# A change to a kernel

A Trainium2 kernel in raw Bass. Each change is traced through the code before it is run; then its result is given, and at the end why.

## The inputs

From the reference program:

~~~python
kernel_name = 'mk_hybrid_d1_jaxref_r4_f16a58'
~~~

The reference program's inputs, by name, type and shape:

~~~text
L0_attn_a_x: float32 [1, 2048, 512]
L0_attn_a_Wq: float32 [384, 512]
L0_attn_a_Wk: float32 [384, 512]
L0_attn_a_Wv: float32 [768, 512]
L0_attn_a_Wa: float32 [6, 512]
L0_attn_a_Wb: float32 [6, 512]
L0_attn_a_A_log: float32 [6]
L0_attn_a_dt_bias: float32 [6]
L0_attn_a_conv_q_w: float32 [384, 1, 4]
L0_attn_a_conv_k_w: float32 [384, 1, 4]
L0_attn_a_conv_v_w: float32 [768, 1, 4]
L0_attn_a_Wg: float32 [768, 512]
L0_attn_a_norm_w: float32 [128]
L0_attn_a_Wo: float32 [512, 768]
L0_attn_b_nu_log: float32 [64]
L0_attn_b_theta_log: float32 [64]
L0_attn_b_B_re: float32 [64, 512]
L0_attn_b_B_im: float32 [64, 512]
L0_attn_b_C_re: float32 [512, 64]
L0_attn_b_C_im: float32 [512, 64]
L0_attn_b_D: float32 [512]
L0_ffn_gate_w: float32 [32, 512]
L0_ffn_gate_bias: float32 [32]
L0_ffn_w1: float32 [32, 512, 256]
L0_ffn_w2: float32 [32, 256, 512]
L0_ffn_w3: float32 [32, 512, 256]
L0_ffn_shared_gate: float32 [512, 512]
L0_ffn_shared_up: float32 [512, 512]
L0_ffn_shared_down: float32 [512, 512]
~~~

## The kernel

This version passes the check below. Parts that the changes do not touch are left out, as marked.

~~~python
from contextlib import ExitStack
import numpy as np
import concourse.bass as bass
from concourse import mybir
F32 = mybir.dt.float32
F32R = mybir.dt.float32r
U32 = mybir.dt.uint32
ALU = mybir.AluOpType
ACT = mybir.ActivationFunctionType
AX = mybir.AxisListType
T = 2048
D = 512
NT = 16
H = 6
DK = 64
E = 32
TB = 256
NB = T // TB
# ... lines 19 to 23 left out
C_BONE = C_MASK + 6 * 128
C_IOTA = C_BONE + 2
C_SGN = C_IOTA + 128
C_U = C_SGN + 2
C_L = C_U + 16
C_TOK = C_L + 16
# ... lines 30 to 36 stand in the diff
    s, t = r[:, None], r[None, :]
    c[:, C_ID:C_ID + 128] = s == t
    c[:, C_TRI:C_TRI + 128] = s <= t
# ... lines 40 to 47 left out
    c[:, C_IOTA:C_IOTA + 128] = np.arange(128)
    c[:, C_TOK:C_TOK + 16] = s + 128 * np.arange(16) - 2 * T
# ... lines 50 to 53 left out
    c[:, C_U:C_U + 16] = j > i
    c[:, C_L:C_L + 16] = j < i
# ... lines 56 to 59 left out
    def at(self, name, i):
        return self.sem, self.by * (i * len(self.names) + self.names.index(name) + 1) if i >= 0 else 0
    def did(self, name, i):
        self.n += self.by
        assert (self.sem, self.n) == self.at(name, i), (name, i)
        return self.sem, self.by
# ... lines 66 to 69 left out
        self.engine, self.seen = engine, {}
    def wait_ge(self, sem, value):
        if value > self.seen.get(sem, 0):
            self.engine.wait_ge(sem, value)
            self.seen[sem] = value
def program(nc, a, out):
    ctx = ExitStack()
    with ctx:
# ... lines 78 to 81 left out
        def steps(name, what, by=1):
            return Steps(sem(name), what, by)
        def sb(name, shape, dt=F32, c=ctx):
            return c.enter_context(nc.sbuf_tensor(name, shape, dt))
        PS = ctx.enter_context(nc.psum_tensor("PS", [128, 8, 512], F32))
        X = sb("X", [128, NT, D])
        CON = sb("CON", [128, C_N])
        ones = sb("ones", [128, 128])
        ident = CON[:, C_ID:C_ID + 128]
        triu = CON[:, C_TRI:C_TRI + 128]
        stri = CON[:, C_STRI:C_STRI + 128]
# ... lines 93 to 98 left out
        c2 = sb("c2", [128, 4])
        tabs = nc.dram_tensor("rot", [2, 128, T], F32, kind="Internal").ap()
        xnd = nc.dram_tensor("moe_in", [T, D], F32, kind="Internal").ap()
        yd = nc.dram_tensor("moe_out", [T, D], F32, kind="Internal").ap()
# ... lines 103 to 145 left out
        S = sb("S", [128, 2, 3, 128], c=att)
        o = sb("o", [128, H, 128], c=att)
        gs = sb("gs", [128, H, 128], c=att)
# ... lines 149 to 230 left out
        def pe_attention(e, w):
# ... lines 232 to 251 left out
            def proj(B, half, b):
# ... lines 253 to 273 left out
                if half == 1 and b == 4:
                    w.wait_ge(*A_NRM.at("sq", B))
                    w.wait_ge(*bank7[0])
                    for j in range(6):
                        for cl in range(2):
                            o0 = cl * 12 + (j // 3) * 6 + j % 3
# ... lines 280 to 323 left out
            def solve(ch, b):
                for gr in range(2):
                    b0, b1 = ((0, 1), (2, 1))[gr]
                    pb, pr = PS[:, b0, 0:384], PS[:, b1, 0:384]
# ... lines 328 to 368 left out
            def outp(ch, b):
                s2, f2, q3, x3, cs = ch % 3, ch % 2, ch // 2 % 3, ch // 2 % 3, span(ch)
# ... lines 371 to 436 left out
        def act_attention(e, w):
# ... lines 438 to 511 left out
            def solve(ch, b):
                for gr in range(2):
                    b0, b1 = ((0, 1), (2, 1))[gr]
                    pb, pr = PS[:, b0, 0:384], PS[:, b1, 0:384]
# ... lines 516 to 584 left out
        def dve_attention(e, w):
# ... lines 586 to 795 left out
            def tables(s, b):
# ... lines 797 to 803 left out
                    e.tensor_tensor(col(3), col(2), col(2), ALU.mult).then_inc(*V_TAB.did("m1", 0))
                    w.wait_ge(*V_TAB.at("m1", 0))
                    e.tensor_scalar(col(3), col(3), -1.0, 1.0, ALU.mult, ALU.add).then_inc(*V_TAB.did("m2", 0))
                    w.wait_ge(*V_TAB.at("m2", 0))
                    e.tensor_scalar(col(3), col(3), 0.0, None, ALU.max).then_inc(*V_TAB.did("m3", 0))
                if s == 0 and b == 2:
                    w.wait_ge(*A_TAB.at("sq", 0))
                    e.tensor_tensor(col(4), col(3), CON[:, C_SGN:C_SGN + 1], ALU.mult).then_inc(*V_TAB.did("c4", 0))
                    e.tensor_scalar(c2[:, 2:3], c2[:, 2:3], 0.15915494309189535, None, ALU.mult).then_inc(*V_TAB.did("t1", 0))
                    w.wait_ge(*V_TAB.at("t1", 0))
                    e.tensor_scalar(c2[:, 3:4], c2[:, 2:3], MAGIC, -MAGIC, ALU.add, ALU.add).then_inc(*V_TAB.did("t2", 0))
                    w.wait_ge(*V_TAB.at("t2", 0))
                    e.tensor_tensor(c2[:, 2:3], c2[:, 2:3], c2[:, 3:4], ALU.subtract).then_inc(*V_TAB.did("t3", 0))
                    w.wait_ge(*V_TAB.at("t3", 0))
                    e.tensor_scalar(c2[:, 3:4], c2[:, 2:3], 4096.0, None, ALU.mult).then_inc(*V_TAB.did("t4", 0))
                    w.wait_ge(*V_TAB.at("t4", 0))
                    e.tensor_scalar(c2[:, 3:4], c2[:, 3:4], MAGIC, -MAGIC, ALU.add, ALU.add).then_inc(*V_TAB.did("t5", 0))
                    w.wait_ge(*V_TAB.at("t5", 0))
                    e.tensor_scalar(col(5), c2[:, 3:4], 1.0 / 4096, None, ALU.mult).then_inc(*V_TAB.did("t6", 0))
                    w.wait_ge(*V_TAB.at("t6", 0))
                    e.tensor_tensor(col(6), c2[:, 2:3], col(5), ALU.subtract).then_inc(*V_TAB.did("u", 0))
# ... lines 825 to 832 left out
                if n < 4 and b == 9:
# ... lines 834 to 841 left out
                    wrap("w2", "w3", n)
                if n < 4 and b == 12:
                    w.wait_ge(*A_ROT.at("s1", n))
# ... lines 845 to 848 left out
        def pool_attention(e, w):
            e.memset(ones[:, :], 1.0).then_inc(*G_INI.did("ones", 0))
# ... lines 851 to 872 left out
            def prep(ch, b):
                if b == 4:
# ... lines 875 to 877 left out
                    e.tensor_tensor(kd[:, ch % 2, :, :, :], kh[:, :, :, :], dG[:, ch, :].rearrange("p (g j) -> p j g", g=2).unsqueeze(3).to_broadcast([128, 3, 2, DK]), ALU.mult).then_inc(*G_PREP.did("kd", ch))
# ... lines 879 to 904 left out
        XNT = sb("XNT", [128, 4, T])
        GW = sb("GW", [128, 4, E])
        GB = sb("GB", [128, E])
        SW = sb("SW", [128, 3, 4, D])
        W13 = sb("W13", [128, NW, 4, 512])
# ... lines 910 to 916 stand in the diff
        xr = ring[:, 0:2 * T].rearrange("p (s k n) -> p s k n", s=2, k=4)
# ... lines 918 to 953 stand in the diff
        eth = sb("eth", [128, 2, 256], c=exp)
        hT = sb("hT", [128, 2, 2, 128], c=exp)
        OB = sb("OB", [128, NOB, D], c=exp)
        exp.close()
# ... lines 958 to 961 left out
        d_gw, d_gb = sem("d_gw"), sem("d_gb")
# ... lines 963 to 968 left out
        d_acc = steps("d_acc", "out", 16)
# ... lines 970 to 974 left out
        P_NX = steps("p_nx", "xt")
        A_NX = steps("a_nx", "xt")
        P_LG = steps("p_lg", "lg")
        P_SH = steps("p_sh", "h0 h1 h2 h3 d0 d1 d2 d3")
# ... lines 979 to 989 stand in the diff
        V_EX = steps("v_ex", "g h")
        V_LI = steps("v_li", "c0 c1 d")
        V_FR = steps("v_fr", "st ag")
        V_FN = steps("v_fn", "re nm")
        A_FS, A_FX, A_FT = steps("a_fs", "sd"), steps("a_fx", "xl"), steps("a_ft", "xt")
        P_FR = steps("p_fr", "xt")
        P_BK = steps("p_bk", "u0 u1 y0 y1 y2 y3")
        V_BK = steps("v_bk", "u0 u1 r g p " + " ".join(f"x{j} s{j} a{j}" for j in range(4)))
        G_BK = steps("g_bk", "p")
        def mixture_beats(m, var, norm, shared, gate, front, back):
# ... lines 1000 to 1004 left out
            piece = 0
            for s in range(4) if m == 0 else range(6):
                n = s - 2 * m
                for b in range(12):
# ... lines 1009 to 1022 left out
                        if n == 1 and b < 5:
                            norm(m, 12 + b)
                    if n >= 1 and b == 0:
# ... lines 1026 to 1039 stand in the diff
                if x + 2 < E:
                    turn(m, x + 2)
                if 0 <= x + 1 < E:
# ... lines 1043 to 1045 left out
        def experts_done(w, m):
            w.wait_ge(*A_OB.at("ob", m * E + E - 1))
            w.wait_ge(*P_DN.at("d", m * E + E - 1))
            w.wait_ge(*V_EX.at("h", m * E + E - 1))
            w.wait_ge(*d_acc.at("out", m * E + E - 1))
        def recurrence_done(w):
            w.wait_ge(*P_BK.at("y3", 3))
            w.wait_ge(*V_BK.at("a3", 3))
            w.wait_ge(*G_BK.at("p", 3))
        def sp_mixture(e, w, m):
            def load(y):
                s, x = y % NW, y % E
                e.dma_start(W13[:, s, :, :], w13v[x]).then_inc(*d_w13[s].did("in", y // NW))
                e.dma_start(W2[:, s, :, :], w2v[x]).then_inc(*d_w2[s].did("in", y // NW))
# ... lines 1060 to 1063 left out
                    e.dma_start(xnd[i * 128:i * 128 + 128, :], XN[:, q % NXN, :]).then_inc(*d_xn[q % NXN].did("out", q // NXN))
            def shared(r, b):
                for tl in ((0, 1) if b == 11 else (2, 3) if b == 12 else ()):
# ... lines 1067 to 1074 stand in the diff
                        load(m * E + x)
            def down(m, x):
# ... lines 1077 to 1079 left out
            if m == 0:
                attention_done(w)
                e.dma_start(GW[:, :, :], a["gw"].rearrange("(c p) n -> p c n", p=128)).then_inc(d_gw, 16)
                e.dma_start(GB[:, :], a["gb"]).then_inc(d_gb, 16)
                for j, n in enumerate(("sg", "su", "sd")):
                    e.dma_start(SW[:, j, :, :], a[n].rearrange("(c p) n -> p c n", p=128)).then_inc(d_sw[j], 16)
            else:
                experts_done(w, 0)
                for j in range(2):
                    e.dma_start(BW[:, j, :, :], a[("bt", "btsw")[j]].rearrange("(c p) n -> p c n", p=128)).then_inc(d_bw, 16)
                for j in range(2):
                    e.dma_start(CWt[:, j, :], a[("ct", "ctsw")[j]]).then_inc(d_ct, 16)
                e.dma_start(DD[:, :], a["dvec"]).then_inc(d_dd, 16)
                for n in range(4):
                    e.dma_start(X[:, 4 * n:4 * n + 4, :], yd[512 * n:512 * n + 512, :].rearrange("(i p) n -> p i n", p=128)).then_inc(d_xi[n], 16)
# ... lines 1095 to 1098 left out
            mixture_beats(m, idle, norm, shared, gate, idle, idle)
            expert_beats(m, idle, idle, down)
        def pe_mixture(e, w, m):
            bank0 = [A_BT.at("bt", m * E - 2)]
            def norm(m, i):
                if i < NT:
                    q = NT * m + i
                    w.wait_ge(*V_NX.at("xn", q))
                    w.wait_ge(*bank0[0])
                    for k in range(4):
                        ins = e.transpose(cols(PS[:, 0, :], k), cols(XN[:, q % NXN, :], k), ident)
                    ins.then_inc(*P_NX.did("xt", q))
                    bank0[0] = A_NX.at("xt", q)
                if i > 0:
                    i = i - 1
                    w.wait_ge(d_gw, 16)
# ... lines 1115 to 1122 stand in the diff
                if b < 8:
                    f, j = b // 2, b % 2
                    bank = 4 + 2 * (f % 2) + j
                    w.wait_ge(d_sw[j], 16)
                    w.wait_ge(*A_NX.at("xt", 4 * r + 3))
                    if f < 2:
                        w.wait_ge(*V_SH.at(f"x{2 * f + j}", r - 1))
                        if n == 0 and f == 0 and m:
                            w.wait_ge(*A_OB.at("ob", m * E - 2 + j))
                    else:
                        w.wait_ge(*V_SH.at(f"h{f - 2}", r))
                    for k in range(4):
                        ins = e.matmul(PS[:, bank, :], SW[:, j, k, f * 128:f * 128 + 128], XNT[:, k, n * 512:n * 512 + 512], start=k == 0, stop=k == 3)
                    if j == 1:
                        ins.then_inc(*P_SH.did(f"h{f}", r))
                for tl, fs in {8: ((0, (0, 1, 2)),), 9: ((1, (0, 1, 2)),), 10: ((0, (3,)), (1, (3,)), (2, (0, 1, 2, 3))), 11: ((3, (0, 1, 2, 3)),)}.get(b, ()):
                    w.wait_ge(d_sw[2], 16)
                    w.wait_ge(*V_SH.at(f"h{2 + tl // 2}", r))
                    for f in fs:
                        w.wait_ge(*V_SH.at(f"h{f}", r))
# ... lines 1143 to 1161 stand in the diff
                for k in range(4):
                    ins = e.transpose(cols(PS[:, 0, :], k), cols(xl[:, i % 4, :], k), ident)
                ins.then_inc(*P_FR.did("xt", i))
                bank0[0] = A_FT.at("xt", i)
            def back(n, b):
                u = n % 2
                if b < 2:
                    w.wait_ge(d_bw, 32)
                    w.wait_ge(*A_FT.at("xt", 4 * n + 3))
                    if n == 0:
                        w.wait_ge(*(A_BT.at("bt", E - 1), V_EX.at("h", E - 1))[b])
                    else:
                        w.wait_ge(*V_BK.at(f"x{2 + b}", n - 1))
                    for k in range(4):
                        ins = e.matmul(PS[:, 1 + 2 * b, :], BW[:, b, k, :], xr[:, u, k, :], start=k == 0, stop=k == 3)
                    ins.then_inc(*P_BK.did(f"u{b}", n))
                if 3 <= b < 7:
# ... lines 1179 to 1181 left out
                    w.wait_ge(*V_BK.at(f"x{j - 2}" if j > 1 else "p", n))
                    w.wait_ge(*G_BK.at("p", n))
                    for k in range(4):
                        y = PS[:, bank, k * 128:k * 128 + 128]
                        e.matmul(y, xr[:, u, k, lt], dD[:, k, :], start=True, stop=False)
                        e.matmul(y, pr[:, 0, lt], CWt[:, 0, k * 128:k * 128 + 128], start=False, stop=False)
                        ins = e.matmul(y, pr[:, 1, lt], CWt[:, 1, k * 128:k * 128 + 128], start=False, stop=True)
                    ins.then_inc(*P_BK.did(f"y{j}", n))
            def turn(m, x):
# ... lines 1191 to 1194 left out
                if x == 1 and m:
                    recurrence_done(w)
# ... lines 1197 to 1199 left out
            def hidden(m, x):
                y = m * E + x
# ... lines 1202 to 1208 stand in the diff
                        ins = e.matmul(PS[:, bank, f * 128:f * 128 + 128], W13[:, y % NW, k, f * 128:f * 128 + 128], BT[:, x % 2, k, :], start=k == 0, stop=k == 3)
                ins.then_inc(*P_HI.did("h", y))
            def down(m, x):
                y = m * E + x
                w.wait_ge(*V_EX.at("h", y))
                w.wait_ge(*d_w2[y % NW].at("in", y // NW))
                w.wait_ge(*A_OB.at("ob", y - 2))
                w.wait_ge(*V_SH.at("x3", 4 * m + 3))
                for k in range(2):
                    ins = e.matmul(PS[:, 4 + x % 2, :], hT[:, x % 2, k, :], W2[:, y % NW, k, :], start=k == 0, stop=k == 1)
# ... lines 1219 to 1221 left out
            mixture_beats(m, idle, norm, shared, gate, front, back)
            expert_beats(m, turn, hidden, down)
        def act_mixture(e, w, m):
            def norm(m, i):
                if i < NT:
                    w.wait_ge(*P_NX.at("xt", NT * m + i))
                    w.wait_ge(*P_SH.at("h3", 4 * m - 1))
                    w.wait_ge(*P_LG.at("lg", NT * m - 1))
                    e.activation(XNT[:, :, i * 128:i * 128 + 128], PS[:, 0, :].rearrange("p (k n) -> p k n", k=4), ACT.Copy).then_inc(*A_NX.did("xt", NT * m + i))
            def shared(r, b):
                if b < 8 and b % 2 == 1:
                    f = b // 2
# ... lines 1234 to 1245 stand in the diff
                    w.wait_ge(*G_INI.at("eps", 0))
                    e.activation(rstd[:, i:i + 1], bmv[:, i, 1:2], ACT.Sqrt, bias=eps[:, :]).then_inc(*A_FS.did("sd", i))
# ... lines 1248 to 1253 left out
                w.wait_ge(*P_FR.at("xt", i - 4))
                e.activation(xl[:, i % 4, :], X[:, i, :], ACT.Identity, bias=nmr[:, i:i + 1], scale=rstd[:, i:i + 1]).then_inc(*A_FX.did("xl", i))
                w.wait_ge(*P_FR.at("xt", i))
                w.wait_ge(*P_BK.at("y3", i // 4 - 2))
                e.activation(xr[:, i // 4 % 2, :, i % 4 * 128:i % 4 * 128 + 128], PS[:, 0, :].rearrange("p (k n) -> p k n", k=4), ACT.Copy).then_inc(*A_FT.did("xt", i))
# ... lines 1259 to 1263 left out
            def hidden(m, x):
                y = m * E + x
                w.wait_ge(*P_HI.at("h", y))
                w.wait_ge(*V_EX.at("h", y - 2))
                e.activation(eth[:, x % 2, :], PS[:, 2 + x % 2, 0:256], ACT.Tanh, scale=0.5).then_inc(*A_TH.did("th", y))
            def down(m, x):
                y = m * E + x
                w.wait_ge(*P_DN.at("d", y))
                w.wait_ge(*d_acc.at("out", y - NOB))
                e.activation(OB[:, y % NOB, :], PS[:, 4 + x % 2, :], ACT.Copy, scale=wslot[:, x:x + 1]).then_inc(*A_OB.did("ob", y))
            if m == 0:
                attention_done(w)
            mixture_beats(m, idle, norm, shared, gate, front, idle)
            expert_beats(m, turn, hidden, down)
        def dve_mixture(e, w, m):
            def col(j):
                return LS[:, j:j + 1]
            def var(m, n):
                ii = slice(4 * n, 4 * n + 4)
                w.wait_ge(*(V_BK.at("a3", n) if m else V_OUT.at("ag", NT - 1)))
                w.wait_ge(*A_FX.at("xl", 4 * n + 3 if m else -1))
                e.tensor_scalar(rstd[:, ii], bmv[:, ii, 1], 1e-5, None, ALU.add).then_inc(*V_NV.did("var", 4 * m + n))
            def norm(m, i):
                if i < NT:
                    q = NT * m + i
                    w.wait_ge(*G_NV.at("rstd", q // 4))
                    w.wait_ge(*P_NX.at("xt", q - NXN))
                    w.wait_ge(*d_xn[q % NXN].at("out", q // NXN - 1))
                    e.tensor_scalar(XN[:, q % NXN, :], X[:, i, :], bmv[:, i, 0:1], rstd[:, i:i + 1], ALU.subtract, ALU.mult).then_inc(*V_NX.did("xn", q))
            def shared(r, b):
# ... lines 1294 to 1301 left out
                for tl in ((0, 1) if b == 11 else (2, 3) if b == 12 else ()):
                    i = 4 * (r % 4) + tl
# ... lines 1304 to 1418 stand in the diff
                    w.wait_ge(*V_NX.at("xn", NT - 1))
                    e.bn_stats(bst[:, i, :], X[:, i, :]).then_inc(*V_FR.did("st", i))
                    w.wait_ge(*V_FR.at("st", i))
                    e.bn_aggr(bmv[:, i, :], bst[:, i, :]).then_inc(*V_FR.did("ag", i))
                if i == 0:
                    experts_done(w, 0)
                    w.wait_ge(d_ct, 32)
                    e.tensor_scalar(CWt[:, 0, :], CWt[:, 0, :], CON[:, C_SGN:C_SGN + 1], None, ALU.mult).then_inc(*V_LI.did("c0", 0))
                    e.tensor_scalar(CWt[:, 1, :], CWt[:, 1, :], -1.0, None, ALU.mult).then_inc(*V_LI.did("c1", 0))
# ... lines 1428 to 1435 left out
                e.reciprocal(rstd[:, i:i + 1], rstd[:, i:i + 1]).then_inc(*V_FN.did("re", i))
                w.wait_ge(*V_FN.at("re", i))
                e.scalar_tensor_tensor(nmr[:, i:i + 1], bmv[:, i, 0:1], -1.0, rstd[:, i:i + 1], ALU.mult, ALU.mult).then_inc(*V_FN.did("nm", i))
            def back(n, b):
                u, ns = n % 2, slice(n * 512, n * 512 + 512)
                if b in (1, 2):
# ... lines 1442 to 1444 left out
                    w.wait_ge(*V_BK.at("r", n - 1))
                    e.scalar_tensor_tensor(bu[:, j, :], PS[:, 1 + 2 * j, :], col(3 + j), (Ct, St)[j][:, ns], ALU.mult, ALU.mult).then_inc(*V_BK.did(f"u{j}", n))
                if b == 2:
                    w.wait_ge(*V_BK.at("u1", n))
                    w.wait_ge(*V_BK.at("g", n - 1))
                    e.tensor_tensor(rr[:, :], bu[:, 0, :], bu[:, 1, :], ALU.add).then_inc(*V_BK.did("r", n))
                    w.wait_ge(*V_BK.at("r", n))
                    w.wait_ge(*V_BK.at("p", n - 2))
                    w.wait_ge(*G_BK.at("p", n - 2))
                    init = 0.0 if n == 0 else gst[:, 1 - u, 511:512]
                    e.tensor_tensor_scan(gst[:, u, :], col(2).to_broadcast([128, 512]), rr[:, :], init, ALU.mult, ALU.add).then_inc(*V_BK.did("g", n))
                    w.wait_ge(*V_BK.at("g", n))
                    w.wait_ge(*P_BK.at("y3", n - 1))
                    e.tensor_tensor(pr[:, 0, :], gst[:, u, :], Ct[:, ns], ALU.mult).then_inc(*V_BK.did("p", n))
                if 4 <= b < 8:
# ... lines 1460 to 1463 left out
                    e.tensor_tensor(X[:, i, :], X[:, i, :], PS[:, 1 + 2 * (j % 2), :], ALU.add).then_inc(*V_BK.did(f"x{j}", n))
                    w.wait_ge(*V_BK.at(f"x{j}", n))
                    e.bn_stats(bst[:, i, :], X[:, i, :]).then_inc(*V_BK.did(f"s{j}", n))
                    w.wait_ge(*V_BK.at(f"s{j}", n))
                    e.bn_aggr(bmv[:, i, :], bst[:, i, :]).then_inc(*V_BK.did(f"a{j}", n))
            def hidden(m, x):
# ... lines 1470 to 1472 left out
                e.scalar_tensor_tensor(s, s, 1.0, PS[:, bank, 0:256], ALU.add, ALU.mult).then_inc(*V_EX.did("g", y))
                w.wait_ge(*V_EX.at("g", y))
                w.wait_ge(*P_DN.at("d", y - 2))
                e.tensor_tensor(hT[:, x % 2, :, :].rearrange("p k n -> p (k n)"), s, PS[:, bank, 256:512], ALU.mult).then_inc(*V_EX.did("h", y))
            if m == 0:
                attention_done(w)
            mixture_beats(m, var, norm, shared, gate, front, back)
            expert_beats(m, idle, hidden, idle)
        def pool_mixture(e, w, m):
# ... lines 1482 to 1485 left out
            def back(n, b):
                if b == 2:
                    w.wait_ge(*V_BK.at("g", n))
                    w.wait_ge(*P_BK.at("y3", n - 1))
                    e.tensor_tensor(pr[:, 1, :], gst[:, n % 2, :], St[:, n * 512:n * 512 + 512], ALU.mult).then_inc(*G_BK.did("p", n))
            def gather(m, x):
                y = m * E + x
                w.wait_ge(*P_TU.at("t", y - NBF))
                e.indirect_dma_start(
                    out=Bf[:, y % NBF, :], out_offset=None, in_=xnd, in_offset=bass.IndirectOffsetOnAxis(ap=slot[:, x:x + 1], axis=0),
# ... lines 1496 to 1502 stand in the diff
                        w.wait_ge(*d_xn[s].at("out", 4 * m + 3))
                    for y in range(NBF):
# ... lines 1505 to 1507 left out
            def down(m, x):
                y = m * E + x
                w.wait_ge(*A_OB.at("ob", y))
                w.wait_ge(*d_base.at("out", NT * m + NT - 1))
                w.wait_ge(*d_acc.at("out", y - 1))
                e.indirect_dma_start(
                    out=ymix[m], out_offset=bass.IndirectOffsetOnAxis(ap=slot[:, x:x + 1], axis=0), in_=OB[:, y % NOB, :], in_offset=None,
                    bounds_check=T - 1, oob_is_err=False, compute_op=ALU.add).then_inc(*d_acc.did("out", y))
# ... lines 1516 to 1521 left out
        def _(e):
# ... lines 1523 to 1527 left out
            w.wait_ge(*d_acc.at("out", 2 * E - 1))
        @block.scalar
        def _(e):
# ... lines 1531 to 1535 left out
        def _(e):
# ... lines 1537 to 1541 left out
        def _(e):
# ... lines 1543 to 1547 left out
        def _(e):
# ... lines 1549 to 1552 left out
def layout(i):
# ... lines 1554 to 1563 left out
    br, bi, cr, ci = (f("attn_b_" + n).T for n in ("B_re", "B_im", "C_re", "C_im"))
    lsm = _np.stack([cat([f("attn_b_nu_log")] * 2), cat([f("attn_b_theta_log")] * 2)], 1)
    d = {
        "x": f("attn_a_x"), "consts": shape_constants(), "small": small, "lsm": lsm,
        "wqkvg": cat([f("attn_a_Wq"), f("attn_a_Wk"), heads(f("attn_a_Wv")), heads(f("attn_a_Wg"))]).T,
        "wab": cat([heads(f("attn_a_Wa")), heads(f("attn_a_Wb"))]).T, "wo": heads(f("attn_a_Wo").T),
# ... lines 1570 to 1590 left out
~~~

## The check

Each version is built for the chip and then run in the instruction-level simulator with its race detector on. The run must end, and the outputs must be finite and agree with the reference within bounds. A version can fail by a data race, a semaphore race, a deadlock, NaN or inf, wrong values, a read of memory that it has not written, or a refusal by the build. The simulator fills memory that was never written with NaN and refuses most reads of bytes that still belong to an earlier tile.

## Change 1, to the kernel above

~~~diff
--- before.py
+++ after.py
@@ -30,7 +30,7 @@
 C_N = C_TOK + 16
 NW, NBF, NOB, NXN = 5, 4, 3, 4
 BEATS = 16
-GATE = 21 + NT
+GATE = 12
 def shape_constants():
     c = np.zeros((128, C_N), np.float32)
     r = np.arange(128)
@@ -910,7 +910,6 @@
         W2 = sb("W2", [128, NW, 2, 512])
         shT = sb("shT", [128, 4, 512])
         sth = sb("sth", [128, 2, 512])
-        wk = sb("wk", [128, NT, 4])
         slot = sb("slot", [128, E], U32)
         wslot = sb("wslot", [128, E])
         ring = W13[:, :, :, :].rearrange("p s k n -> p (s k n)")
@@ -918,36 +917,35 @@
         Ct, St = ring[:, 2 * T:3 * T], ring[:, 3 * T:4 * T]
         xl = ring[:, 4 * T:5 * T].rearrange("p (s n) -> p s n", s=4)
         rec = ExitStack()
-        BW = sb("BW", [128, 2, 4, 128], c=rec)
-        CWt = sb("CWt", [128, 2, 512], c=rec)
+        ring2 = W2[:, :, :, :].rearrange("p s k n -> p (s k n)")
+        BW = ring2[:, 0:1024].rearrange("p (j k n) -> p j k n", j=2, k=4)
+        CWt, bu, gst, pr = (ring2[:, 1024 * i:1024 * i + 1024].rearrange("p (j n) -> p j n", j=2) for i in range(1, 5))
         DD = sb("DD", [128, 4], c=rec)
         dD = sb("dD", [128, 4, 128], c=rec)
         nmr = sb("nmr", [128, NT], c=rec)
-        bu = sb("bu", [128, 2, 512], c=rec)
         rr = sb("rr", [128, 512], c=rec)
-        gst = sb("gst", [128, 2, 512], c=rec)
-        pr = sb("pr", [128, 2, 512], c=rec)
+        gat = ExitStack()
+        sc = sb("sc", [128, 4, E], c=gat)
+        sbi = sb("sbias", [128, 4, E], c=gat)
+        oh = sb("oh", [128, 4, 4, E], c=gat)
+        m8 = sb("m8", [128, 4, 4, 8], c=gat)
+        gsum = sb("gsum", [128, 4, 4], c=gat)
+        cmp = sb("cmp", [128, 4, 4, 4], c=gat)
+        cm2 = sb("cm2", [128, 4, 4, 4], c=gat)
+        cnt = sb("cnt", [128, 4, 4], c=gat)
+        v8 = sb("v8", [128, 4, 8], c=gat)
+        i8 = sb("i8", [128, 4, 8], U32, c=gat)
+        i8f = sb("i8f", [128, 4, 8], c=gat)
+        ws = sb("ws", [128, 4], c=gat)
+        msk = sb("msk", [128, 4, E], c=gat)
+        cum = sb("cum", [128, 5, E], c=gat)
+        tmp = sb("gtmp", [128, 4, 4, E], c=gat)
+        pk = sb("pk", [128, 4, 4], c=gat)
+        wk = sb("wk", [128, 4, 4], c=gat)
+        onepos = sb("onepos", [128, 2, 4, 128], c=gat)
+        oe = sb("oe", [128, 2, 4, 2 * E], c=gat)
+        gat.close()
         rec.close()
-        gat = ExitStack()
-        sc = sb("sc", [128, NT, E], c=gat)
-        sbi = sb("sbias", [128, NT, E], c=gat)
-        oh = sb("oh", [128, 4, NT, E], c=gat)
-        m8 = sb("m8", [128, NT, 4, 8], c=gat)
-        gsum = sb("gsum", [128, NT, 4], c=gat)
-        cmp = sb("cmp", [128, NT, 4, 4], c=gat)
-        cm2 = sb("cm2", [128, NT, 4, 4], c=gat)
-        cnt = sb("cnt", [128, NT, 4], c=gat)
-        v8 = sb("v8", [128, NT, 8], c=gat)
-        i8 = sb("i8", [128, NT, 8], U32, c=gat)
-        i8f = sb("i8f", [128, NT, 8], c=gat)
-        ws = sb("ws", [128, NT], c=gat)
-        msk = sb("msk", [128, NT, E], c=gat)
-        cum = sb("cum", [128, NT, E], c=gat)
-        tmp = sb("gtmp", [128, 2, NT, E], c=gat)
-        pk = sb("pk", [128, 4, NT], c=gat)
-        onepos = sb("onepos", [128, 2, 4, 128], c=gat)
-        oe = m8[:, :, :, :].rearrange("p i g n -> p (i g n)").rearrange("p (u k n) -> p u k n", u=2, k=4)
-        gat.close()
         exp = ExitStack()
         Bf = sb("Bf", [128, NBF, D], c=exp)
         BT = sb("BT", [128, 2, 4, 128], c=exp)
@@ -979,11 +977,9 @@
         A_SH = steps("a_sh", "t0 t1 t2 t3")
         V_SH = steps("v_sh", "g0 h0 g1 h1 g2 h2 g3 h3 x0 x1 x2 x3")
         A_GT = steps("a_gt", "sc")
-        V_GT = steps("v_gt", " ".join(
-            ["s1", "sc", "sb", "m8", "gs", "ge", "gt", "gu", "gl", "gc", "cr", "cn", "sm", "v8", "i8", "if", "oh", "m1", "m2", "mk"]
-            + [f"c{i}" for i in range(NT)] + [f"{x}{k}" for k in range(4) for x in "pq"] + [f"{x}{k}" for k in range(4) for x in "uw"]
-            + ["ws", "we", "wr", "wk"] + [f"o{i}" for i in range(NT)] + ["slot", "map"]))
-        P_GT = steps("p_gt", " ".join(["pos"] + [f"m{i}" for i in range(NT)]))
+        V_GT = steps("v_gt", "s1 sc sb m8 gs ge gt gu gl gc cr cn sm v8 i8 if oh m1 m2 mk c0 c1 c2 c3 c4 p q u w ws we wr wk o0 o1 o2 o3")
+        V_MAP = steps("v_map", "slot map")
+        P_GT = steps("p_gt", "pos m0 m1 m2 m3")
         G_BF = steps("g_bf", "zero")
         P_TU, P_HI, P_DN = steps("p_tu", "t"), steps("p_hi", "h"), steps("p_dn", "d")
         A_BT, A_TH, A_OB = steps("a_bt", "bt"), steps("a_th", "th"), steps("a_ob", "ob")
@@ -1026,14 +1022,11 @@
                         shared(4 * m + n - 1, 12)
                     if n >= 0:
                         shared(4 * m + n, b)
-                    if (n == 1 and b >= 5 or n > 1) if m == 0 else s == 5:
-                        for _ in range((1 if piece < 20 else 2) if m == 0 else 3):
-                            if piece < GATE:
-                                gate(m, piece)
+                        for _ in range(1 + (m == 0 and b % 4 == 3)):
+                            if piece < 4 * GATE:
+                                gate(4 * m + piece // GATE, piece % GATE)
                             piece += 1
-            while piece < GATE:
-                gate(m, piece)
-                piece += 1
+            gate(4 * m + 4, 0)
             shared(4 * m + 3, 12)
         def expert_beats(m, turn, hidden, down):
             for x in range(-2, E):
@@ -1067,8 +1060,8 @@
                     i = 4 * (r % 4) + tl
                     w.wait_ge(*V_SH.at(f"x{tl}", r))
                     e.dma_start(ymix[m][i * 128:i * 128 + 128, :], X[:, i, :]).then_inc(*d_base.did("out", 4 * r + tl))
-            def gate(m, p):
-                if p == 0:
+            def gate(r, p):
+                if r == 4 * m + (2 if m == 0 else 3) and p == 0:
                     if m == 1:
                         recurrence_done(w)
                     for x in range(NW):
@@ -1115,8 +1108,10 @@
                     w.wait_ge(*A_NX.at("xt", NT * m + i))
                     if m and i == 0:
                         w.wait_ge(*V_EX.at("h", m * E - 2))
+                    if i % 4 == 0:
+                        w.wait_ge(*A_GT.at("sc", 4 * m + i // 4 - 2))
                     for k in range(4):
-                        ins = e.matmul(PS[:, 2, i * E:i * E + E], XNT[:, k, i * 128:i * 128 + 128], GW[:, k, :], start=k == 0, stop=k == 3)
+                        ins = e.matmul(PS[:, 2, i % 8 * E:i % 8 * E + E], XNT[:, k, i * 128:i * 128 + 128], GW[:, k, :], start=k == 0, stop=k == 3)
                     ins.then_inc(*P_LG.did("lg", NT * m + i))
             def shared(r, b):
                 n = r % 4
@@ -1143,19 +1138,21 @@
                         ins = e.matmul(PS[:, 4 + tl, :], shT[:, f, tl * 128:tl * 128 + 128], SW[:, 2, f, :], start=f == 0, stop=f == 3)
                     if fs[-1] == 3:
                         ins.then_inc(*P_SH.did(f"d{tl}", r))
-            def gate(m, p):
-                if p == 10:
-                    w.wait_ge(*V_GT.at(f"c{NT - 1}", m))
-                    if m:
-                        w.wait_ge(*V_BK.at("x3", 3))
-                    e.matmul(PS[:, 3, :], stri, msk[:, :, :].rearrange("p i n -> p (i n)"), start=True, stop=False)
-                    e.matmul(PS[:, 3, :], ones[:, :], cum[:, :, :].rearrange("p i n -> p (i n)"), start=False, stop=True).then_inc(*P_GT.did("pos", m))
-                if 20 <= p < 20 + NT:
-                    i = p - 20
-                    w.wait_ge(*V_GT.at(f"o{i}", m))
+            def gate(r, p):
+                n = r - 4 * m
+                if n == 4:
+                    return
+                if p == 5:
+                    w.wait_ge(*V_GT.at("c3", r))
+                    w.wait_ge(*V_GT.at("p", r - 1))
+                    e.matmul(PS[:, 2, 256:384], stri, msk[:, :, :].rearrange("p i n -> p (i n)"), start=True, stop=False)
+                    e.matmul(PS[:, 2, 256:384], ones[:, :], cum[:, 0:4, :].rearrange("p i n -> p (i n)"), start=False, stop=True).then_inc(*P_GT.did("pos", r))
+                if p >= 8:
+                    i = p - 8
+                    w.wait_ge(*V_GT.at(f"o{i}", r))
                     for k in range(4):
-                        ins = e.matmul(PS[:, 2, 0:2 * E], onepos[:, i % 2, k, :], oe[:, i % 2, k, :], start=i == 0 and k == 0, stop=i == NT - 1 and k == 3)
-                    ins.then_inc(*P_GT.did(f"m{i}", m))
+                        ins = e.matmul(PS[:, 2, 384:384 + 2 * E], onepos[:, i % 2, k, :], oe[:, i % 2, k, :], start=n == 0 and i == 0 and k == 0, stop=n == 3 and i == 3 and k == 3)
+                    ins.then_inc(*P_GT.did(f"m{i}", r))
             def front(i):
                 w.wait_ge(*A_FX.at("xl", i))
                 w.wait_ge(*bank0[0])
@@ -1202,7 +1199,7 @@
                 bank = 2 + x % 2
                 w.wait_ge(*A_BT.at("bt", y))
                 w.wait_ge(*d_w13[y % NW].at("in", y // NW))
-                w.wait_ge(*V_GT.at("map", m))
+                w.wait_ge(*V_MAP.at("map", m))
                 w.wait_ge(*V_EX.at("h", y - 2))
                 for f in range(4):
                     for k in range(4):
@@ -1234,12 +1231,13 @@
                     w.wait_ge(*P_SH.at(f"h{f}", r))
                     w.wait_ge(*(V_SH.at(f"h{f - 2}", r) if f > 1 else V_SH.at(f"h{f + 2}", r - 1)))
                     e.activation(sth[:, f % 2, :], PS[:, 4 + 2 * (f % 2), :], ACT.Tanh, scale=0.5).then_inc(*A_SH.did(f"t{f}", r))
-            def gate(m, p):
-                if p == 0:
-                    w.wait_ge(*P_LG.at("lg", NT * m + NT - 1))
-                    if m:
-                        recurrence_done(w)
-                    e.activation(sc[:, :, :], PS[:, 2, :].rearrange("p (i n) -> p i n", n=E), ACT.Exp, scale=-1.0).then_inc(*A_GT.did("sc", m))
+            def gate(r, p):
+                n = r - 4 * m
+                if n < 4 and p == 0:
+                    w.wait_ge(*P_LG.at("lg", 4 * r + 3))
+                    w.wait_ge(*V_GT.at("u", r - 1))
+                    o = n % 2 * 128
+                    e.activation(sc[:, :, :], PS[:, 2, o:o + 128].rearrange("p (i n) -> p i n", n=E), ACT.Exp, scale=-1.0).then_inc(*A_GT.did("sc", r))
             def front(i):
                 def sd(i):
                     w.wait_ge(*V_FR.at("ag", i))
@@ -1304,115 +1302,113 @@
                     w.wait_ge(*P_SH.at(f"d{tl}", r))
                     w.wait_ge(*V_NX.at("xn", 4 * r + tl))
                     e.scalar_tensor_tensor(X[:, i, :], PS[:, 4 + tl, :], 0.5, X[:, i, :], ALU.mult, ALU.add).then_inc(*V_SH.did(f"x{tl}", r))
-            def gate(m, p):
-                def after(name):
-                    w.wait_ge(*V_GT.at(name, m))
+            def gate(r, p):
+                def after(name, r=r):
+                    w.wait_ge(*V_GT.at(name, r))
+                n = r - 4 * m
+                if n == 4:
+                    w.wait_ge(*P_GT.at("m3", r - 1))
+                    w.wait_ge(*d_acc.at("out", m * E - 1))
+                    e.tensor_scalar(slot[:, :], PS[:, 2, 384:384 + E], float(2 * T), None, ALU.add).then_inc(*V_MAP.did("slot", m))
+                    e.tensor_copy(wslot[:, :], PS[:, 2, 384 + E:384 + 2 * E]).then_inc(*V_MAP.did("map", m))
+                    return
                 sbg = sbi[:, :, :].rearrange("p i (g n) -> p i g n", g=4)
-                gi = gsum[:, :, :].unsqueeze(3).to_broadcast([128, NT, 4, 4])
-                gj = gsum[:, :, :].unsqueeze(2).to_broadcast([128, NT, 4, 4])
-                cu = CON[:, C_U:C_U + 16].rearrange("p (i j) -> p i j", j=4).unsqueeze(1).to_broadcast([128, NT, 4, 4])
-                cl = CON[:, C_L:C_L + 16].rearrange("p (i j) -> p i j", j=4).unsqueeze(1).to_broadcast([128, NT, 4, 4])
+                gi = gsum[:, :, :].unsqueeze(3).to_broadcast([128, 4, 4, 4])
+                gj = gsum[:, :, :].unsqueeze(2).to_broadcast([128, 4, 4, 4])
+                cu = CON[:, C_U:C_U + 16].rearrange("p (i j) -> p i j", j=4).unsqueeze(1).to_broadcast([128, 4, 4, 4])
+                cl = CON[:, C_L:C_L + 16].rearrange("p (i j) -> p i j", j=4).unsqueeze(1).to_broadcast([128, 4, 4, 4])
                 if p == 0:
-                    w.wait_ge(*A_GT.at("sc", m))
+                    w.wait_ge(*A_GT.at("sc", r))
                     w.wait_ge(d_gb, 16)
-                    e.tensor_scalar(sc[:, :, :], sc[:, :, :], 1.0, None, ALU.add).then_inc(*V_GT.did("s1", m))
+                    e.tensor_scalar(sc[:, :, :], sc[:, :, :], 1.0, None, ALU.add).then_inc(*V_GT.did("s1", r))
                     after("s1")
-                    e.reciprocal(sc[:, :, :], sc[:, :, :]).then_inc(*V_GT.did("sc", m))
+                    e.reciprocal(sc[:, :, :], sc[:, :, :]).then_inc(*V_GT.did("sc", r))
                     after("sc")
-                    e.tensor_tensor(sbi[:, :, :], sc[:, :, :], GB[:, :].unsqueeze(1).to_broadcast([128, NT, E]), ALU.add).then_inc(*V_GT.did("sb", m))
-                if 1 <= p < 5:
+                    e.tensor_tensor(sbi[:, :, :], sc[:, :, :], GB[:, :].unsqueeze(1).to_broadcast([128, 4, E]), ALU.add).then_inc(*V_GT.did("sb", r))
+                if p == 1:
                     after("sb")
-                    for i in range(4 * p - 4, 4 * p):
+                    for i in range(4):
                         for k in range(4):
                             ins = e.max(m8[:, i, k, :], sbi[:, i, k * 8:k * 8 + 8])
-                    if p == 4:
-                        ins.then_inc(*V_GT.did("m8", m))
-                if p == 5:
+                    ins.then_inc(*V_GT.did("m8", r))
+                if p == 2:
                     after("m8")
-                    e.tensor_tensor(gsum[:, :, :], m8[:, :, :, 0], m8[:, :, :, 1], ALU.add).then_inc(*V_GT.did("gs", m))
+                    e.tensor_tensor(gsum[:, :, :], m8[:, :, :, 0], m8[:, :, :, 1], ALU.add).then_inc(*V_GT.did("gs", r))
                     after("gs")
-                    e.tensor_tensor(cmp[:, :, :, :], gi, gj, ALU.is_ge).then_inc(*V_GT.did("ge", m))
-                    e.tensor_tensor(cm2[:, :, :, :], gi, gj, ALU.is_gt).then_inc(*V_GT.did("gt", m))
+                    e.tensor_tensor(cmp[:, :, :, :], gi, gj, ALU.is_ge).then_inc(*V_GT.did("ge", r))
+                    e.tensor_tensor(cm2[:, :, :, :], gi, gj, ALU.is_gt).then_inc(*V_GT.did("gt", r))
                     after("ge")
-                    e.tensor_tensor(cmp[:, :, :, :], cmp[:, :, :, :], cu, ALU.mult).then_inc(*V_GT.did("gu", m))
+                    e.tensor_tensor(cmp[:, :, :, :], cmp[:, :, :, :], cu, ALU.mult).then_inc(*V_GT.did("gu", r))
                     after("gt")
-                    e.tensor_tensor(cm2[:, :, :, :], cm2[:, :, :, :], cl, ALU.mult).then_inc(*V_GT.did("gl", m))
+                    e.tensor_tensor(cm2[:, :, :, :], cm2[:, :, :, :], cl, ALU.mult).then_inc(*V_GT.did("gl", r))
                     after("gl")
-                    e.tensor_tensor(cmp[:, :, :, :], cmp[:, :, :, :], cm2[:, :, :, :], ALU.add).then_inc(*V_GT.did("gc", m))
+                    e.tensor_tensor(cmp[:, :, :, :], cmp[:, :, :, :], cm2[:, :, :, :], ALU.add).then_inc(*V_GT.did("gc", r))
                     after("gc")
-                    e.tensor_reduce(cnt[:, :, :], cmp[:, :, :, :], AX.X, ALU.add).then_inc(*V_GT.did("cr", m))
+                    e.tensor_reduce(cnt[:, :, :], cmp[:, :, :, :], AX.X, ALU.add).then_inc(*V_GT.did("cr", r))
                     after("cr")
-                    e.tensor_scalar(cnt[:, :, :], cnt[:, :, :], 2.0, None, ALU.is_ge).then_inc(*V_GT.did("cn", m))
+                    e.tensor_scalar(cnt[:, :, :], cnt[:, :, :], 2.0, None, ALU.is_ge).then_inc(*V_GT.did("cn", r))
                     after("cn")
-                    e.tensor_tensor(sbg, sbg, cnt[:, :, :].unsqueeze(3).to_broadcast([128, NT, 4, 8]), ALU.mult).then_inc(*V_GT.did("sm", m))
+                    e.tensor_tensor(sbg, sbg, cnt[:, :, :].unsqueeze(3).to_broadcast([128, 4, 4, 8]), ALU.mult).then_inc(*V_GT.did("sm", r))
+                if p == 3:
+                    after("sm")
+                    for i in range(4):
+                        ins = e.max(v8[:, i, :], sbi[:, i, :])
+                    ins.then_inc(*V_GT.did("v8", r))
+                    after("v8")
+                    for i in range(4):
+                        ins = e.max_index(i8[:, i, :], v8[:, i, :], sbi[:, i, :])
+                    ins.then_inc(*V_GT.did("i8", r))
+                    after("i8")
+                    e.tensor_copy(i8f[:, :, :], i8[:, :, :]).then_inc(*V_GT.did("if", r))
+                    after("if")
+                    io = CON[:, C_IOTA:C_IOTA + 32].unsqueeze(1).to_broadcast([128, 4, E])
+                    for k in range(4):
+                        ins = e.tensor_tensor(oh[:, k, :, :], io, i8f[:, :, k:k + 1].to_broadcast([128, 4, E]), ALU.is_equal)
+                    ins.then_inc(*V_GT.did("oh", r))
+                if p == 4:
+                    after("oh")
+                    w.wait_ge(*P_GT.at("pos", r - 1))
+                    e.tensor_tensor(msk[:, :, :], oh[:, 0, :, :], oh[:, 1, :, :], ALU.add).then_inc(*V_GT.did("m1", r))
+                    after("m1")
+                    e.tensor_tensor(msk[:, :, :], msk[:, :, :], oh[:, 2, :, :], ALU.add).then_inc(*V_GT.did("m2", r))
+                    after("m2")
+                    e.tensor_tensor(msk[:, :, :], msk[:, :, :], oh[:, 3, :, :], ALU.add).then_inc(*V_GT.did("mk", r))
+                    if n == 0:
+                        e.memset(cum[:, 0, :], 0.0).then_inc(*V_GT.did("c0", r))
+                    else:
+                        after("c4", r - 1)
+                        e.tensor_copy(cum[:, 0, :], cum[:, 4, :]).then_inc(*V_GT.did("c0", r))
+                    for i in range(4):
+                        after(f"c{i}")
+                        e.tensor_tensor(cum[:, i + 1, :], cum[:, i, :], msk[:, i, :], ALU.add).then_inc(*V_GT.did(f"c{i + 1}", r))
                 if p == 6:
-                    after("sm")
-                    for i in range(NT):
-                        ins = e.max(v8[:, i, :], sbi[:, i, :])
-                    ins.then_inc(*V_GT.did("v8", m))
+                    pos = PS[:, 2, 256:384].rearrange("p (i n) -> p i n", n=E).unsqueeze(1).to_broadcast([128, 4, 4, E])
+                    w.wait_ge(*P_GT.at("pos", r))
+                    e.tensor_tensor(tmp[:, :, :, :], oh[:, :, :, :], pos, ALU.mult).then_inc(*V_GT.did("p", r))
+                    after("p")
+                    e.tensor_reduce(pk[:, :, :], tmp[:, :, :, :], AX.X, ALU.add).then_inc(*V_GT.did("q", r))
                 if p == 7:
-                    after("v8")
-                    for i in range(NT):
-                        ins = e.max_index(i8[:, i, :], v8[:, i, :], sbi[:, i, :])
-                    ins.then_inc(*V_GT.did("i8", m))
-                if p == 8:
-                    after("i8")
-                    e.tensor_copy(i8f[:, :, :], i8[:, :, :]).then_inc(*V_GT.did("if", m))
-                    after("if")
-                    io = CON[:, C_IOTA:C_IOTA + 32].unsqueeze(1).to_broadcast([128, NT, E])
-                    for k in range(4):
-                        ins = e.tensor_tensor(oh[:, k, :, :], io, i8f[:, :, k:k + 1].to_broadcast([128, NT, E]), ALU.is_equal)
-                    ins.then_inc(*V_GT.did("oh", m))
-                if p == 9:
-                    after("oh")
-                    e.tensor_tensor(msk[:, :, :], oh[:, 0, :, :], oh[:, 1, :, :], ALU.add).then_inc(*V_GT.did("m1", m))
-                    after("m1")
-                    e.tensor_tensor(msk[:, :, :], msk[:, :, :], oh[:, 2, :, :], ALU.add).then_inc(*V_GT.did("m2", m))
-                    after("m2")
-                    e.tensor_tensor(msk[:, :, :], msk[:, :, :], oh[:, 3, :, :], ALU.add).then_inc(*V_GT.did("mk", m))
-                    e.memset(cum[:, 0, :], 0.0).then_inc(*V_GT.did("c0", m))
-                    for i in range(1, NT):
-                        after(f"c{i - 1}")
-                        e.tensor_tensor(cum[:, i, :], cum[:, i - 1, :], msk[:, i - 1, :], ALU.add).then_inc(*V_GT.did(f"c{i}", m))
-                if 11 <= p < 15:
-                    k = p - 11
-                    pos = PS[:, 3, :].rearrange("p (i n) -> p i n", n=E)
-                    w.wait_ge(*P_GT.at("pos", m))
-                    if k > 1:
-                        after(f"q{k - 2}")
-                    e.tensor_tensor(tmp[:, k % 2, :, :], oh[:, k, :, :], pos, ALU.mult).then_inc(*V_GT.did(f"p{k}", m))
-                    after(f"p{k}")
-                    e.tensor_reduce(pk[:, k, :], tmp[:, k % 2, :, :], AX.X, ALU.add).then_inc(*V_GT.did(f"q{k}", m))
-                if 15 <= p < 19:
-                    k = p - 15
-                    after(f"q{k + 2}" if k < 2 else f"w{k - 2}")
-                    e.tensor_tensor(tmp[:, k % 2, :, :], oh[:, k, :, :], sc[:, :, :], ALU.mult).then_inc(*V_GT.did(f"u{k}", m))
-                    after(f"u{k}")
-                    e.tensor_reduce(wk[:, :, k], tmp[:, k % 2, :, :], AX.X, ALU.add).then_inc(*V_GT.did(f"w{k}", m))
-                if p == 19:
-                    after("w3")
-                    e.tensor_reduce(ws[:, :], wk[:, :, :], AX.X, ALU.add).then_inc(*V_GT.did("ws", m))
+                    after("q")
+                    e.tensor_tensor(tmp[:, :, :, :], oh[:, :, :, :], sc[:, :, :].unsqueeze(1).to_broadcast([128, 4, 4, E]), ALU.mult).then_inc(*V_GT.did("u", r))
+                    after("u")
+                    e.tensor_reduce(wk[:, :, :], tmp[:, :, :, :], AX.X, ALU.add).then_inc(*V_GT.did("w", r))
+                    after("w")
+                    e.tensor_reduce(ws[:, :], wk[:, :, :].rearrange("p k i -> p i k"), AX.X, ALU.add).then_inc(*V_GT.did("ws", r))
                     after("ws")
-                    e.tensor_scalar(ws[:, :], ws[:, :], 1e-20, None, ALU.add).then_inc(*V_GT.did("we", m))
+                    e.tensor_scalar(ws[:, :], ws[:, :], 1e-20, None, ALU.add).then_inc(*V_GT.did("we", r))
                     after("we")
-                    e.reciprocal(ws[:, :], ws[:, :]).then_inc(*V_GT.did("wr", m))
+                    e.reciprocal(ws[:, :], ws[:, :]).then_inc(*V_GT.did("wr", r))
                     after("wr")
-                    e.tensor_tensor(wk[:, :, :], wk[:, :, :], ws[:, :].unsqueeze(2).to_broadcast([128, NT, 4]), ALU.mult).then_inc(*V_GT.did("wk", m))
-                if 20 <= p < 20 + NT:
-                    i = p - 20
-                    u = i % 2
+                    e.tensor_tensor(wk[:, :, :], wk[:, :, :], ws[:, :].unsqueeze(1).to_broadcast([128, 4, 4]), ALU.mult).then_inc(*V_GT.did("wk", r))
+                if p >= 8:
+                    i = p - 8
+                    u, c = i % 2, C_TOK + 4 * n + i
                     after("wk")
-                    if i > 1:
-                        w.wait_ge(*P_GT.at(f"m{i - 2}", m))
+                    w.wait_ge(*(P_GT.at(f"m{i - 2}", r) if i > 1 else P_GT.at(f"m{i + 2}", r - 1)))
                     e.tensor_tensor(onepos[:, u, :, :], CON[:, C_IOTA:C_IOTA + 128].unsqueeze(1).to_broadcast([128, 4, 128]),
                                     pk[:, :, i].unsqueeze(2).to_broadcast([128, 4, 128]), ALU.is_equal)
-                    e.tensor_scalar(oe[:, u, :, 0:E], oh[:, :, i, :], CON[:, C_TOK + i:C_TOK + i + 1], None, ALU.mult)
-                    e.tensor_tensor(oe[:, u, :, E:2 * E], oh[:, :, i, :], wk[:, i, :].unsqueeze(2).to_broadcast([128, 4, E]), ALU.mult).then_inc(*V_GT.did(f"o{i}", m))
-                if p == 20 + NT:
-                    w.wait_ge(*P_GT.at(f"m{NT - 1}", m))
-                    w.wait_ge(*d_acc.at("out", m * E - 1))
-                    e.tensor_scalar(slot[:, :], PS[:, 2, 0:E], float(2 * T), None, ALU.add).then_inc(*V_GT.did("slot", m))
-                    e.tensor_copy(wslot[:, :], PS[:, 2, E:2 * E]).then_inc(*V_GT.did("map", m))
+                    e.tensor_scalar(oe[:, u, :, 0:E], oh[:, :, i, :], CON[:, c:c + 1], None, ALU.mult)
+                    e.tensor_tensor(oe[:, u, :, E:2 * E], oh[:, :, i, :], wk[:, :, i].unsqueeze(2).to_broadcast([128, 4, E]), ALU.mult).then_inc(*V_GT.did(f"o{i}", r))
             def front(i):
                 def moments(i):
                     w.wait_ge(d_xi[i // 4], 16)
@@ -1496,7 +1492,7 @@
                     bounds_check=T - 1, oob_is_err=False).then_inc(*d_bf[y % NBF].did("in", y // NBF))
             def turn(m, x):
                 if x == 0:
-                    w.wait_ge(*V_GT.at("map", m))
+                    w.wait_ge(*V_MAP.at("map", m))
                     e.memset(Bf[:, :, :], 0.0).then_inc(*G_BF.did("zero", m))
                     w.wait_ge(*G_BF.at("zero", m))
                     for s in range(NXN):
~~~

### Trace

1. Hunks in order.
 - `GATE = 12`; `wk` leaves the persistent buffers.
 - `BW`, `CWt`, `bu`, `gst`, `pr` become views of `W2`. `gat` is now allocated while `rec` is open, with four-tile shapes, and `oe` gets its own bytes.
 - `V_GT` and `P_GT` count per round r. `V_MAP` is new.
 - `mixture_beats` runs gate pieces inside `n >= 0`, then `gate(4 * m + 4, 0)`.
 - The SP weight load moves to round 2 (m=0) or round 3 (m=1).
 - PE logits go to bank 2 at `i % 8 * E`. The positions move from bank 3 to bank 2, columns 256:384. The map moves to bank 2, columns 384:448.
 - `hidden` and the pool `turn` wait on `V_MAP`. ACT's Exp runs per round. The DVE gate is rewritten per round.

2. Do the pieces fit? For m=0 each n gives 12 + 3 = 15 pieces, so 60 against 48, and the surplus is guarded. For m=1, n = 0..3 gives exactly 48. In m=0, n=0, beats 0,1,2 do pieces 0,1,2; beat 3 does 3,4; beats 4,5,6 do 5,6,7; beat 7 does 8,9; beats 8,9 do 10,11; beat 10 starts round 1. Every round completes before the final call.

3. Do the `did` orders match the names? DVE issues s1, sc, sb, m8, gs, ge, gt, gu, gl, gc, cr, cn, sm, v8, i8, if, oh, m1, m2, mk, c0..c4, p, q, u, w, ws, we, wr, wk, o0..o3, which is the string's order. PE issues pos, m0..m3. Waits at r-1 = -1 return 0. `V_MAP` issues slot, then map. The counts agree.

4. Logit reuse: tiles 8..11 overwrite columns 0:128. At i=8, PE waits `A_GT.at("sc", 0)`, which is round 0's Exp. At i=12 it waits for sc of round 1. At m=1, i=0, it waits for sc of round 2. The columns are protected in first, middle and last rounds.

5. Other reuse across rounds. ACT rewrites `sc` only after `V_GT.at("u", r - 1)`, its last reader. DVE rewrites `msk` and `cum` after `P_GT.at("pos", r - 1)`. Carry: `after("c4", r - 1)` precedes the copy of `cum[:, 4, :]` into row 0, and for n=0 there is a memset. `onepos`/`oe` slot u for i=0 waits m2 of r-1, and for i=1 waits m3 of r-1. PE rewrites the positions after `V_GT.at("p", r - 1)`. Each is closed by its quoted wait.

6. Shapes: `wk` is now [k, i]; w writes [128,4,4] from `tmp` reduced over E. `ws` reduces the "p i k" view, leaving i, and the division broadcasts `ws` over k. `wk[:, :, i]` gives four k values. The token column is `C_TOK + 4 * n + i`, running 0..15. The multiply reading `pos` has one PSUM input and one SBUF input, which is legal for VectorE.

7. Could the new `W2` views be overwritten early? The expert 0..4 loads for m=1 start at r == 7, p == 0, after `recurrence_done(w)`. The `BW` and `CWt` loads follow `experts_done(w, 0)`. `bu`, `gst` and `pr` are first written in `back`, after DVE's `experts_done(w, 0)` in `front`. For m=0 the load at round 2 has no recurrence data to spare. ACT loses its `recurrence_done`, but `gat` no longer shares bytes with `rec`, so that wait has nothing to protect.

8. Bank 2 now has three tenants on PE, and ACT and DVE read it. Is access by bank ordered? Exp of round 0 waits `P_LG.at("lg", 3)` and reads columns 0:128. The logits of tile 4 have no direct wait on that Exp, because `A_GT.at("sc", 4 * m + i // 4 - 2)` is index -1. Likewise DVE's read of `PS[:, 2, 256:384]` waits only for pos, while tile logits may be written. The columns are disjoint, but the Trainium skill's PSUM page says a different address in the same bank and quadrant still collides if the accesses coincide. The long `shared` matmuls may separate them in time; no printed wait rules the conflict out. The precise norm beats (lines 1009 to 1022) are left out. This is a possible bank conflict.

9. Does the map sum survive across rounds? Its flags are `start=n==0 and i==0 and k==0` and `stop=n==3 and i==3 and k==3`, so one accumulation of 64 matmuls stays open from round 0 to round 3. Between rounds, PE runs, in program order:
 - round 0: pos (start), m0..m3 into 384:448, the first with start;
 - round 1, p == 5: `e.matmul(PS[:, 2, 256:384], stri, ..., start=True, stop=False)`, then m0..m3 with start=False;
 - rounds 2 and 3: the same.
 By the Trainium skill's PSUM page, a matmul that opens a group clears the written bits of the whole 2 KiB bank in the quadrants written, not just its own columns. The pos matmul writes all 128 partitions of bank 2. So after round 1's pos the bits of 384:448 are clear, and round 1's first m0 matmul (start=False) overwrites round 0's sum. Its k=1..3 and m1..m3 then add properly. Rounds 2 and 3 each discard what came before.

10. Can any order avoid this? Pieces are sequential on PE, so pos of round r+1 always lies between m3 of r and m0 of r+1. Logit matmuls with `start=k == 0` also fall in the same bank, and may discard still more within rounds 0 and 1. The second pos matmul follows its first directly, so the positions themselves are sound. Old code put pos in bank 3 and ran the map matmuls after all logits, so its open group had bank 2 alone.

11. Effect by numbers: at the final `slot` read, columns 384:416 hold only round 3's tokens 1536..2047, encoded as token - 4096. Slots of the tokens of rounds 0..2 hold 0, so adding 4096 gives 4096, above `bounds_check=T - 1`, with `oob_is_err=False`. Those rows are skipped. `Bf` is zeroed beforehand, and `wslot` there is 0. So experts contribute nothing for 1536 of 2048 tokens: finite and wrong. Since `ymix` still receives the base rows, no NaN arises.

12. Remaining: the final `gate(4 * m + 4, 0)` returns on PE, skips on ACT by `n < 4`, fails the SP test, and on DVE waits m3 of the last round. `hidden` takes bank 2 only after `V_MAP.at("map", m)`. The new `gat` buffers total roughly 14 KiB and the old ones were larger; the space total cannot be formed.

13. Weighing: the cleared map accumulation is certain on every schedule and, by the PSUM page, yields finite wrong values. The same-bank access of step 8 would be met earlier if the race check works by bank, but depends on overlap. The forecast is wrong values, with a bank conflict as the main alternative.

Verdict before the run: it gives wrong values (chance of passing: 8 in 100).

### Result

The version failed with a data race.

~~~text
PsumBankConflict: PSUM bank conflict (core 0): DVE READ(PS) and the earlier PE WRITE(PS) both use PSUM bank 2, partitions 0-31, and nothing orders them: the earlier instruction is PE instruction #4114 and engine DVE is only synchronized with PE instructions through #4106.
Prior Instruction I-12931 :  PE Matmult out=[dt.float32@PS_set+1024:[[4096, 128], [1, 32]]] in=[dt.float32@GW_set+96:[[128, 128], [1, 32]], dt.float32@XNT_set+7168:[[8192, 128], [1, 128]]] start_tensor_calc=False stop_tensor_calc=True tile_size=(128, 128) tile_position=(0, 0)  update:S[p_lg]++1
Current Instruction I-6025 : DVE TensorTensor wait:S[p_gt]>=1 out=[dt.float32@gtmp_set:[[512, 128], [1, 512]]] in=[dt.float32@oh_set:[[512, 128], [1, 512]], dt.float32@PS_set+1280:[[4096, 128], [0, 4], [1, 128]]] op=AluOpType.mult  update:S[v_gt]++1
~~~

## Trying a fix

Step 8 found it: I-6025, round 0's multiply reading `pos`, meets PE #4114, tile 8's last logit matmul, in bank 2; DVE has seen only #4106. The repair must order every bank 2 access, so logits move into `gate`. Step 9's cleared map is summed on DVE.

~~~diff
--- before.py
+++ after.py
@@ -945,4 +945,5 @@
         onepos = sb("onepos", [128, 2, 4, 128], c=gat)
         oe = sb("oe", [128, 2, 4, 2 * E], c=gat)
+        macc = sb("macc", [128, 2 * E], c=gat)
         gat.close()
         rec.close()
@@ -978,5 +979,5 @@
         V_SH = steps("v_sh", "g0 h0 g1 h1 g2 h2 g3 h3 x0 x1 x2 x3")
         A_GT = steps("a_gt", "sc")
-        V_GT = steps("v_gt", "s1 sc sb m8 gs ge gt gu gl gc cr cn sm v8 i8 if oh m1 m2 mk c0 c1 c2 c3 c4 p q u w ws we wr wk o0 o1 o2 o3")
+        V_GT = steps("v_gt", "s1 sc sb m8 gs ge gt gu gl gc cr cn sm v8 i8 if oh m1 m2 mk c0 c1 c2 c3 c4 p q u w ws we wr wk o0 o1 o2 o3 mp")
         V_MAP = steps("v_map", "slot map")
         P_GT = steps("p_gt", "pos m0 m1 m2 m3")
@@ -1103,15 +1104,4 @@
                     ins.then_inc(*P_NX.did("xt", q))
                     bank0[0] = A_NX.at("xt", q)
-                if i > 0:
-                    i = i - 1
-                    w.wait_ge(d_gw, 16)
-                    w.wait_ge(*A_NX.at("xt", NT * m + i))
-                    if m and i == 0:
-                        w.wait_ge(*V_EX.at("h", m * E - 2))
-                    if i % 4 == 0:
-                        w.wait_ge(*A_GT.at("sc", 4 * m + i // 4 - 2))
-                    for k in range(4):
-                        ins = e.matmul(PS[:, 2, i % 8 * E:i % 8 * E + E], XNT[:, k, i * 128:i * 128 + 128], GW[:, k, :], start=k == 0, stop=k == 3)
-                    ins.then_inc(*P_LG.did("lg", NT * m + i))
             def shared(r, b):
                 n = r % 4
@@ -1143,4 +1133,14 @@
                 if n == 4:
                     return
+                if p == 0:
+                    w.wait_ge(d_gw, 16)
+                    w.wait_ge(*A_NX.at("xt", 4 * r + 3))
+                    w.wait_ge(*V_GT.at("mp", r - 1))
+                    if m and n == 0:
+                        w.wait_ge(*V_EX.at("h", m * E - 2))
+                    for i in range(4 * n, 4 * n + 4):
+                        for k in range(4):
+                            ins = e.matmul(PS[:, 2, i % 8 * E:i % 8 * E + E], XNT[:, k, i * 128:i * 128 + 128], GW[:, k, :], start=k == 0, stop=k == 3)
+                        ins.then_inc(*P_LG.did("lg", NT * m + i))
                 if p == 5:
                     w.wait_ge(*V_GT.at("c3", r))
@@ -1152,5 +1152,5 @@
                     w.wait_ge(*V_GT.at(f"o{i}", r))
                     for k in range(4):
-                        ins = e.matmul(PS[:, 2, 384:384 + 2 * E], onepos[:, i % 2, k, :], oe[:, i % 2, k, :], start=n == 0 and i == 0 and k == 0, stop=n == 3 and i == 3 and k == 3)
+                        ins = e.matmul(PS[:, 2, 384:384 + 2 * E], onepos[:, i % 2, k, :], oe[:, i % 2, k, :], start=i == 0 and k == 0, stop=i == 3 and k == 3)
                     ins.then_inc(*P_GT.did(f"m{i}", r))
             def front(i):
@@ -1308,8 +1308,8 @@
                 n = r - 4 * m
                 if n == 4:
-                    w.wait_ge(*P_GT.at("m3", r - 1))
+                    after("mp", r - 1)
                     w.wait_ge(*d_acc.at("out", m * E - 1))
-                    e.tensor_scalar(slot[:, :], PS[:, 2, 384:384 + E], float(2 * T), None, ALU.add).then_inc(*V_MAP.did("slot", m))
-                    e.tensor_copy(wslot[:, :], PS[:, 2, 384 + E:384 + 2 * E]).then_inc(*V_MAP.did("map", m))
+                    e.tensor_scalar(slot[:, :], macc[:, 0:E], float(2 * T), None, ALU.add).then_inc(*V_MAP.did("slot", m))
+                    e.tensor_copy(wslot[:, :], macc[:, E:2 * E]).then_inc(*V_MAP.did("map", m))
                     return
                 sbg = sbi[:, :, :].rearrange("p i (g n) -> p i g n", g=4)
@@ -1410,4 +1410,11 @@
                     e.tensor_scalar(oe[:, u, :, 0:E], oh[:, :, i, :], CON[:, c:c + 1], None, ALU.mult)
                     e.tensor_tensor(oe[:, u, :, E:2 * E], oh[:, :, i, :], wk[:, :, i].unsqueeze(2).to_broadcast([128, 4, E]), ALU.mult).then_inc(*V_GT.did(f"o{i}", r))
+                    if i == 3:
+                        w.wait_ge(*P_GT.at("m3", r))
+                        if n == 0:
+                            e.tensor_copy(macc[:, :], PS[:, 2, 384:384 + 2 * E]).then_inc(*V_GT.did("mp", r))
+                        else:
+                            after("mp", r - 1)
+                            e.tensor_tensor(macc[:, :], macc[:, :], PS[:, 2, 384:384 + 2 * E], ALU.add).then_inc(*V_GT.did("mp", r))
             def front(i):
                 def moments(i):
~~~

Bank 2 now passes strictly from four logit tiles to Exp, to `pos`, to DVE, to the map matmuls and to `mp`; the next round's logits wait for `mp`. Each round's complete map enters `macc`, so no cleared bit loses data. `macc` adds 256 bytes; `rec` plus `gat` stay below `exp`. `V_GT` gains one step, matched by one `did`. The remaining risk is an unexercised second-mixture hazard around the `W2` views or left-out beats, which the first failure may have hidden. Chance of passing: 77 in 100.

The patched version passed the check.

The passing run confirms that no unordered pair is left on bank 2 and that the numbers agree; the patched version was not run on a chip. It cures the fault: a round's logits wait for `mp`, and each reader waits for the last PE write. It gives up issuing logits from `norm` beside the gate's reads, and the map sum held in PSUM. The `macc` hunks were not tested alone.

## Why change 1 failed

The deciding rule is order by bank and quadrant, whatever the columns; it is in the message and in the Trainium skill's PSUM page. That page measures `PSUM_COLLISION` and wrong reads for overlapping accesses at disjoint columns, so a chip is harmed whenever the two overlap (not run). Before the change, positions had bank 3, and Exp waited for all 16 tiles' logits in bank 2.

The trace in hindsight. Step 8 reached the fault, then weakened it to "The long `shared` matmuls may separate them in time", and step 13 said that it "depends on overlap". A race detector asks for an ordering wait, and separation in time is not one. Neither the printed `p == 6` wait nor the tile's `A_GT` wait orders the pair. Whether the tile's `A_NX` wait does, through DVE's `norm`, depends on the norm beats that are left out; the message shows that it does not. Step 13 also ranked by certainty of damage, though the map sum is first cleared only after round 0's read.

Steps 9 to 11 name a second fault, the cleared map sum. By the skill page that reasoning holds, but no run shows it alone. The patched version does not have it, since it closes the map group each round and sums in `macc`.

To carry over. When a change puts several tenants in one PSUM bank, list every pair of accesses by two different engines among PE, ACT and DVE that share the bank and a 32-partition quadrant, reads and writes alike. Demand that semaphore waits order each pair, directly or through another engine, even when columns are disjoint. Treat a missing order as the first failure, ahead of a numeric fault that shows only in the output.
